# A change to a kernel

A Trainium2 kernel in Tile for eight cores. Each change is traced through the code before it is run; then its result is given, and at the end why.

## The inputs

From the reference program:

~~~python
kernel_name = 'mk_seq_postln_d1_jaxref_r4_67778f'
~~~

The reference program's inputs, by name, type and shape, before any split over the cores:

~~~text
L0_attn_x: bfloat16 [8, 512, 256]
L0_attn_Wqkv: bfloat16 [256, 768]
L0_attn_Wo: bfloat16 [256, 256]
L0_attn_bo: bfloat16 [256]
L0_ffn_ln1_w: bfloat16 [256]
L0_ffn_ln1_b: bfloat16 [256]
L0_ffn_w_qkv: bfloat16 [256, 768]
L0_ffn_w_proj: bfloat16 [256, 256]
L0_ffn_ln2_w: bfloat16 [256]
L0_ffn_ln2_b: bfloat16 [256]
L0_ffn_gate_w: bfloat16 [256, 8]
L0_ffn_gate_b: bfloat16 [8]
L0_ffn_w1: bfloat16 [8, 256, 1024]
L0_ffn_w2: bfloat16 [8, 1024, 256]
~~~

## The kernel

This version passes the check below. Parts that the changes do not touch are left out, as marked.

~~~python
import math
import numpy as np
import concourse.bass as bass
from concourse import mybir
from concourse.libnrt import PhysicalAddress, get_dma_mask_from_physical, logical_to_physical_core_id
A = mybir.ActivationFunctionType
ALU = mybir.AluOpType
AX = mybir.AxisListType
BF = mybir.dt.bfloat16
FP = mybir.dt.float16
F32 = mybir.dt.float32
I32 = mybir.dt.int32
T, D, H, HD, E, HID = 512, 256, 16, 16, 8, 1024
NT = T // 128
CORES = ("core_a", "core_b", "hbm")
def input_shard_spec():
    return {"L0_attn_x": (CORES, None, None)}
def _tables():
    half = HD // 2
    inv = 1.0 / 10000.0 ** (np.arange(half, dtype=np.float32) / np.float32(half))
    tok = np.arange(T, dtype=np.float32).reshape(128, NT).T.reshape(-1)
    ang = tok[None, :] * inv[:, None]
    c, s = np.cos(ang), np.sin(ang)
    ct = np.concatenate([c, c], 0)
    st = np.concatenate([-s, s], 0)
    return np.concatenate([np.tile(ct, (8, 1)), np.tile(st, (8, 1))], 1).astype(np.float32)
def kernel(tc, ins, outs):
# ... lines 28 to 33 left out
    rev = np.tile(E - np.arange(E, dtype=np.float32), (128, 1))
# ... lines 35 to 38 left out
    iota_d = nc.inline_tensor(np.concatenate([np.tile(0.0 + np.arange(T), (128, 1)), eye], 1).astype(np.float16), name="iota_d")
    EPS = 1e-5
    with tc.sbuf_pool(name="w", bufs=1) as wp:
        mats = wp.tile([128, 3, 128], BF, name="mats")
        nc.sync.dma_start(out=mats[:, 0:2], in_=mats_d[:, 0:256].rearrange("p (a b) -> p a b", a=2))
        x = wp.tile([128, NT, D], BF, name="x")
        xv = ins["L0_attn_x"][0].rearrange("(p t) d -> p t d", t=NT)
        nc.scalar.dma_start(out=x[:, 0:2], in_=xv[:, 0:2])
        wqkv = wp.tile([128, 2, 3 * D], BF, name="wqkv")
# ... lines 48 to 50 left out
        rope = wp.tile([128, 2, T], BF, name="rope")
        nc.scalar.dma_start(out=x[:, 2:4], in_=xv[:, 2:4])
        nc.sync.dma_start(out=rope[:], in_=rope_d[:].rearrange("p (a b) -> p a b", a=2))
        eyef = wp.tile([128, 142], F32, name="eyef")
# ... lines 55 to 58 left out
        iotah = wp.tile([128, T + 128], FP, name="iotah")
        nc.sync.dma_start(out=iotah[:], in_=iota_d[:])
        iota, eyeh = iotah[:, 0:T], iotah[:, T:T + 128]
        wo = wp.tile([128, 2, D], BF, name="wo")
        nc.sync.dma_start(out=wo[:], in_=ins["L0_attn_Wo"][:, :].rearrange("(k p) n -> p k n", p=128))
        bo = wp.tile([128, D], BF, name="bo")
        nc.sync.dma_start(out=bo[:], in_=ins["L0_attn_bo"][:].rearrange("(o n) -> o n", o=1).to_broadcast([128, D]))
        lnrow = wp.tile([8, 128], BF, name="lnrow")
        for i, n in enumerate(("ln1_w", "ln1_b", "ln2_w", "ln2_b")):
            nc.sync.dma_start(out=lnrow[2 * i:2 * i + 2, :], in_=ins["L0_ffn_" + n][:].rearrange("(k p) -> k p", p=128))
        wqkv2 = wp.tile([128, 2, 3 * D], BF, name="wqkv2")
        nc.sync.dma_start(out=wqkv2[:], in_=ins["L0_ffn_w_qkv"][:, :].rearrange("(k p) n -> p k n", p=128))
        wpj = wp.tile([128, 2, D], BF, name="wpj")
        nc.sync.dma_start(out=wpj[:], in_=ins["L0_ffn_w_proj"][:, :].rearrange("(k p) n -> p k n", p=128))
        gw = wp.tile([128, 2, E], BF, name="gw")
        nc.sync.dma_start(out=gw[:], in_=ins["L0_ffn_gate_w"][:, :].rearrange("(k p) n -> p k n", p=128))
        gb = wp.tile([1, E], BF, name="gb")
        nc.sync.dma_start(out=gb[:], in_=ins["L0_ffn_gate_b"][:].rearrange("(o n) -> o n", o=1))
        w1 = wp.tile([128, E, 2, HID], BF, name="w1")
        w2 = wp.tile([128, E, 8, D], BF, name="w2")
        for e in range(E):
            nc.sync.dma_start(out=w1[:, e], in_=ins["L0_ffn_w1"][e].rearrange("(k p) h -> p k h", p=128))
            nc.sync.dma_start(out=w2[:, e], in_=ins["L0_ffn_w2"][e].rearrange("(k p) h -> p k h", p=128))
        pid = nc.sync.partition_id()
        nc.scalar.preload_act_table_set("natural_log_exp_and_others")
        eps = wp.tile([128, 2], F32, name="eps")
        nc.vector.memset(eps[:, 0:1], 1e-6)
        nc.vector.memset(eps[:, 1:2], EPS)
        mhalf = wp.tile([128, 4], F32, name="mhalf")
        nc.gpsimd.memset(mhalf[:], -0.5)
        onesr = wp.tile([1, 128], BF, name="onesr")
        nc.vector.memset(onesr[:], 1.0)
        onesb = wp.tile([128, 128], BF, name="onesb")
        nc.gpsimd.memset(onesb[:], 1.0)
        onesh = wp.tile([128, 128], FP, name="onesh")
        nc.gpsimd.memset(onesh[:], 1.0)
        onesm = wp.tile([128, 128], FP, name="onesm")
        nc.gpsimd.memset(onesm[:], 1.0 / D)
        one8 = wp.tile([128, E], F32, name="one8")
        nc.gpsimd.memset(one8[:], 1.0)
        cz = wp.tile([128, E + 1], F32, name="cz")
        nc.gpsimd.memset(cz[:], 0.0)
        vaug1, vaug2 = [], []
        for h in range(2):
            v_ = wp.tile([128, 2, H, 17], BF, name=f"vaug1_{h}")
            nc.gpsimd.memset(v_[:, :, :, 16:17], 1.0)
            vaug1.append(v_)
        for h in range(2):
            v_ = wp.tile([128, 2, H, 17], FP, name=f"vaug2_{h}")
            nc.gpsimd.memset(v_[:, :, :, 16:17], 1.0)
            vaug2.append(v_)
        wsw = wp.tile([128, 2, 2, 16, 2, 8], BF, name="wsw")
        wv4 = wqkv[:, :, 0:512].rearrange("p k (s h c i) -> p k s h c i", s=2, c=2, i=8)
        def swap(m, eng):
            hs = slice(8 * m, 8 * m + 8)
            for k in range(2):
                for c in range(2):
                    eng.tensor_copy(wsw[:, k, :, hs, c, :], wv4[:, k, :, hs, 1 - c, :])
        xb = wp.tile([128, NT, D], FP, name="xb")
        swap(0, nc.vector)
        swap(1, nc.gpsimd)
        nc.gpsimd.tensor_tensor(xb[:], x[:], bo[:].unsqueeze(1).to_broadcast([128, NT, D]), ALU.add)
        wsw2 = wsw[:].rearrange("p k s h c i -> p k (s h c i)")
        def forward(safe):
            a_cm, r_cm = tc.sbuf_pool(name="a", bufs=1), tc.sbuf_pool(name="r", bufs=3)
            ap = a_cm.__enter__()
            rp = r_cm.__enter__()
            rsum = ap.tile([128, 2, NT, H], F32, name="rsum")
            QUADS = [(m, par) for m in range(2) for par in range(2)]
            at_cm = tc.sbuf_pool(name="at", bufs=1)
            atp = at_cm.__enter__()
            x1 = atp.tile([128, NT, D], F32, name="x1")
            x2 = ap.tile([128, NT, D], F32, name="x2")
            x3 = ap.tile([128, NT, D], F32, name="x3")
            z2h = [ap.tile([128, 2, D], FP, name=f"z2h{h}") for h in range(2)]
            lnc = ap.tile([128, 8], F32, name="lnc")
            hT = [atp.tile([128, 2, 256], FP, name=f"hT{h}") for h in range(2)]
            xT = [atp.tile([128, 2, 256], BF, name=f"xT{h}") for h in range(2)]
            O1 = [atp.tile([128, 2, D], BF, name=f"O1_{h}") for h in range(2)]
            O2 = [atp.tile([128, 2, D], FP, name=f"O2_{h}") for h in range(2)]
            KQ = [[atp.tile([128, 2, 256], BF, name=f"k1_{m}{h}") for h in range(2)] for m in range(2)]
            KT = [[KQ[m][h][:, 0] for h in range(2)] for m in range(2)]
            QT = [[[atp.tile([128, 256], BF, name=f"q1_{m}{c}{h}") for h in range(2)] for c in range(2)] for m in range(2)]
            KT2 = [[atp.tile([128, 256], FP, name=f"k2_{m}{h}") for h in range(2)] for m in range(2)]
            QT2 = [[[atp.tile([128, 256], FP, name=f"q2_{m}{c}{h}") for h in range(2)] for c in range(2)] for m in range(2)]
            x1g = ap.tile([128, NT, E], F32, name="x1g")
            good = ap.tile([128, 5], F32, name="good")
            ghl = ap.tile([128, 2, 2, E], FP, name="ghl")
            cbt = ap.tile([128, E], F32, name="cbt")
            wg = ap.tile([128, 2, 2, E], FP, name="wg")
            ohb = ap.tile([128, NT, E], BF, name="ohb")
            ohl = ap.tile([128, NT, E], BF, name="ohl")
            yts = [ap.tile([128, 2, T], BF, name=f"yt{i}") for i in range(3)]
            ps_cm = tc.psum_pool(name="ps", bufs=3)
            psp = ps_cm.__enter__()
            pm_cm = tc.psum_pool(name="pm", bufs=1)
            pmp = pm_cm.__enter__()
            def misc(shape, dt=F32):
                return pmp.tile(shape, dt, tag="m", name="m", bufs=1)
            def one(tag, shape, dt=F32):
                return (psp if tag == "s" else pmp).tile(shape, dt, tag=tag, name=tag, **({} if tag == "s" else {"bufs": 1}))
            def scores(KT, QT, ai, m, par, qh, kp):
                ss = [psp.tile([128, 2, 2, 256], F32, tag="s", name="s") for _ in range(2)]
                for kk in range(2):
                    for g in range(4):
                        r = slice(32 * g, 32 * g + 32)
                        nc.tensor.matmul(ss[g // 2][:, g % 2, kk, :], KT[m][kp][r, kk * 128:(kk + 1) * 128], QT[m][par][qh][r, :], start=True, stop=True)
                out = []
                for u in range(2):
                    P = atp.tile([128, 2, 2, 256], BF, tag="P", name="P", bufs=18)
                    nc.scalar.activation(P[:], ss[u][:], A.Exp, scale=0.25)
                    out.append(P)
                return out
            def values(Ps, V, O, ai, m, par, qh):
                last = ai == 1 and qh == 1 and m == 1 and par == 1
                av = one("av", [128, 2, 4, 17])
                rec = rp.tile([128, 2, 4], F32, tag="rec", name="rec")
                Ov = O[qh][:].rearrange("p t (m g c i) -> p t m g c i", m=2, c=2, i=16)
                for tt in range(2):
                    for g in range(4):
                        h = m * 8 + 2 * g + par
                        for kt in range(NT):
                            nc.tensor.matmul(av[:, tt, g, :], Ps[kt // 2][g // 2][:, g % 2, kt % 2, tt * 128:(tt + 1) * 128], V[kt // 2][:, kt % 2, h, :], start=(kt == 0), stop=(kt == NT - 1))
                    if last:
                        nc.vector.reciprocal(rec[:, tt], av[:, tt, :, 16])
                        nc.vector.tensor_tensor(Ov[:, tt, m, :, par, :], av[:, tt, :, 0:16], rec[:, tt, :].unsqueeze(2).to_broadcast([128, 4, 16]), ALU.mult)
                    if tt == 0:
                        yield
                if not last:
                    nc.vector.reciprocal(rec[:], av[:, :, :, 16])
                for tt in range(0 if last else 2):
                    nc.vector.tensor_tensor(Ov[:, tt, m, :, par, :], av[:, tt, :, 0:16], rec[:, tt, :].unsqueeze(2).to_broadcast([128, 4, 16]), ALU.mult)
                den = rsum[:, ai].rearrange("p t (m c g) -> p t m c g", m=2, c=2)[:, 2 * qh:2 * qh + 2, m, par, :]
                nc.vector.tensor_copy(den, av[:, :, :, 16])
                yield
            def rsqrt(outp, inp):
                nc.gpsimd.tensor_tensor(outp, inp, mhalf[:, 0:inp.shape[1]], ALU.pow)
            def stats(mv, src):
                st = rp.tile([128, 6], F32, tag="st", name="st")
                nc.vector.bn_stats(st[:], src)
                nc.vector.bn_aggr(mv, st[:])
            def norm(out, src, mv, r):
                nc.vector.tensor_scalar(out, src, mv, r, ALU.subtract, ALU.mult)
            def xtr(h, tag):
                m_ = one(tag, [128, 2, 2, 128], BF)
                for k in range(2):
                    for t in range(2):
                        nc.tensor.transpose(m_[:, k, t, :], x[:, 2 * h + t, k * 128:(k + 1) * 128], identb)
                nc.vector.tensor_copy(xT[h][:].rearrange("p a b -> p (a b)"), m_[:].rearrange("p k a b -> p (k a b)"))
            def prep(m, h, ta, tb):
# ... lines 209 to 216 left out
                sq = rp.tile([128, 2, 256], BF, tag="sq", name="sq")
                if m == 0:
                    nc.scalar.activation(sq[:], pA[:], A.Square)
                tt = rp.tile([128, 2, 2, 256], BF, tag="tt", name="tt")
                nc.vector.tensor_tensor(tt[:, 1], pB[:], rc[1], ALU.mult)
                nc.vector.tensor_tensor(tt[:, 0], pA[:], rc[0], ALU.mult)
                q = rp.tile([128, 2, 256], BF, tag="q", name="q")
# ... lines 224 to 228 left out
                l = rp.tile([128, 2, 256], F32, tag="l", name="l")
                nc.scalar.activation(l[:], ms[:], A.Ln, bias=eps[:, 0:1])
                rr = rp.tile([128, 2, 256], BF, tag="rr", name="rr")
                nc.scalar.activation(rr[:], l[:], A.Exp, scale=-0.5)
                kq = KQ[m][h]
                nc.vector.tensor_tensor(kq[:], q[:], rr[:], ALU.mult)
                for par in range(2):
                    nc.vector.tensor_scalar(QT[m][par][h][:], kq[:, 1], eyef[:, 128 + par:129 + par], None, ALU.mult)
                yield
            def vproj(h):
                mv_ = one(("m", "av")[h], [128, 2, D])
                for t in range(2):
                    for k in range(2):
                        nc.tensor.matmul(mv_[:, t, :], xT[h][:, k, t * 128:(t + 1) * 128], wqkv[:, k, 512:768], start=(k == 0), stop=(k == 1))
                nc.vector.tensor_copy(vaug1[h][:, :, :, 0:16], mv_[:].rearrange("p t (h i) -> p t h i", h=H))
            def gate_prep():
                m_ = misc([128, 8], BF)
                nc.tensor.transpose(m_[:], lnrow[:], mats[0:8, 0, 0:8])
                nc.vector.tensor_copy(lnc[:], m_[:])
                mt = misc([128, 2, 2, 128], BF)
                for k in range(2):
                    for c in range(2):
                        nc.tensor.transpose(mt[:, c, k, :], wpj[:, k, c * 128:(c + 1) * 128], identb)
                wt = rp.tile([128, 2, 2, 128], BF, tag="wt", name="wt", bufs=1)
                nc.vector.tensor_copy(wt[:], mt[:])
                gp = rp.tile([128, 2, 2, E], F32, tag="gp", name="gp", bufs=1)
                for k in range(2):
                    nc.vector.tensor_scalar(gp[:, 0, k, :], gw[:, k, :], lnc[:, 4 + k:5 + k], None, ALU.mult)
                    nc.vector.tensor_scalar(gp[:, 1, k, :], gw[:, k, :], lnc[:, 6 + k:7 + k], None, ALU.mult)
                gh = rp.tile([128, 2, 2, 2, E], FP, tag="gh", name="gh", bufs=1)
                nc.vector.tensor_copy(gh[:, 0], gp[:])
                nc.vector.tensor_tensor(gh[:, 1], gp[:], gh[:, 0], ALU.subtract)
                yield
                mg = misc([128, 2, E])
                for c in range(2):
                    for i in range(4):
                        nc.tensor.matmul(mg[:, c, :], (onesm, onesh)[c][:], gh[:, i // 2, c, i % 2, :], start=(i == 0), stop=(i == 3 and c == 0))
                nc.tensor.matmul(mg[:, 1, :], onesr[:], gb[:], start=False, stop=True)
                nc.vector.tensor_copy(cbt[:], mg[:, 1, :])
                gpp = rp.tile([128, 2, E], F32, tag="gpp", name="gpp", bufs=1)
# ... lines 269 to 271 left out
                nc.vector.tensor_tensor(ghl[:, 1], gpp[:], ghl[:, 0], ALU.subtract)
                yield
                mw = misc([128, 2, E])
                for k in range(2):
# ... lines 276 to 278 left out
                nc.vector.tensor_tensor(wg[:, 1], mw[:], wg[:, 0], ALU.subtract)
                yield
            def vproj2(qh, tag):
                mv_ = one(tag, [128, 2, D])
                for tt in range(2):
                    for k in range(2):
                        nc.tensor.matmul(mv_[:, tt, :], hT[qh][:, k, tt * 128:(tt + 1) * 128], wqkv2[:, k, 512:768], start=(k == 0), stop=(k == 1))
                nc.vector.tensor_copy(vaug2[qh][:, :, :, 0:16], mv_[:].rearrange("p t (h i) -> p t h i", h=H))
            def post1(qh):
                t0 = 2 * qh
                ta = "m" if qh == 0 else "av"
                u = misc([128, 2, D])
                nc.tensor.matmul(u[:].rearrange("p a b -> p (a b)"), eyeh, xb[:, t0:t0 + 2, :].rearrange("p a b -> p (a b)"), start=True, stop=False)
                yield
                mo = one("av", [128, 2, 2, 128], BF)
                for tt in range(2):
                    for k in range(2):
                        nc.tensor.transpose(mo[:, k, tt, :], O1[qh][:, tt, k * 128:(k + 1) * 128], identb)
                oT = rp.tile([128, 2, 2, 128], BF, tag="oT", name="oT")
                nc.vector.tensor_copy(oT[:], mo[:])
                yield
                for tt in range(2):
                    for k in range(2):
                        nc.tensor.matmul(u[:, tt, :], oT[:, k, tt, :], wo[:, k, :], start=False, stop=(tt == 1 and k == 1))
                mv = rp.tile([128, 2, 2], F32, tag="mv", name="mv")
                for tt in range(2):
                    stats(mv[:, tt, :], u[:, tt, :])
                vv = rp.tile([128, 4], F32, tag="vv", name="vv")
                rs = rp.tile([128, 4], F32, tag="rs", name="rs")
                nc.gpsimd.tensor_scalar(vv[:, 0:2], mv[:, :, 1], 1.0 + EPS, EPS * EPS, ALU.mult, ALU.add)
                rsqrt(rs[:, 0:2], vv[:, 0:2])
                nc.gpsimd.tensor_scalar(vv[:, 2:4], mv[:, :, 1], EPS, None, ALU.add)
                rsqrt(rs[:, 2:4], vv[:, 2:4])
                z = rp.tile([128, 2, D], FP, tag="z", name="z")
                for tt in range(2):
                    norm(z[:, tt, :], u[:, tt, :], mv[:, tt, 0:1], rs[:, tt:tt + 1])
                for tt in range(2):
                    norm(x1[:, t0 + tt, :], u[:, tt, :], mv[:, tt, 0:1], rs[:, 2 + tt:3 + tt])
                yield
                mz = one(ta, [128, 2, 2, 128], FP)
                for tt in range(2):
                    for k in range(2):
                        nc.tensor.transpose(mz[:, k, tt, :], z[:, tt, k * 128:(k + 1) * 128], eyeh)
                for k in range(2):
                    nc.vector.tensor_scalar(hT[qh][:, k, :], mz[:, k].rearrange("p a b -> p (a b)"), lnc[:, k:k + 1], lnc[:, 2 + k:3 + k], ALU.mult, ALU.add)
                yield
                for m in range(2):
                    ps = one("m" if m == 0 else ta, [128, 2, 256])
                    for s_ in range(2):
                        off = (1 - s_) * 256 + m * 128
                        for k in range(2):
                            nc.tensor.matmul(ps[:, s_, :], wqkv2[:, k, off:off + 128], hT[qh][:, k, :], start=(k == 0), stop=(k == 1))
                    nc.vector.tensor_copy(KT2[m][qh][:], ps[:, 0, :])
                    for par in range(2):
                        nc.vector.tensor_scalar(QT2[m][par][qh][:], ps[:, 1, :], eyef[:, 128 + par:129 + par], None, ALU.mult)
                    yield
                if qh == 1:
                    vproj2(1, "m")
                    yield
            def x1gate(qh):
                t0 = 2 * qh
                mx_ = misc([128, 2, 2, 128])
                for tt in range(2):
                    for k in range(2):
                        nc.tensor.transpose(mx_[:, k, tt, :], x1[:, t0 + tt, k * 128:(k + 1) * 128], identf)
                    if tt == 0:
                        yield
                xf = rp.tile([128, 2, 2, 2, 128], FP, tag="xf", name="xf", bufs=1)
                nc.vector.tensor_copy(xf[:, 0], mx_[:])
                nc.vector.tensor_tensor(xf[:, 1], mx_[:], xf[:, 0], ALU.subtract)
                yield
                ml = misc([128, 2, E])
                for tt in range(2):
                    for i, (k, a, b) in enumerate((k, a, b) for a, b in ((0, 0), (0, 1), (1, 0)) for k in range(2)):
                        nc.tensor.matmul(ml[:, tt, :], xf[:, a, k, tt, :], ghl[:, b, k, :], start=(i == 0), stop=(i == 5))
                nc.vector.tensor_copy(x1g[:, t0:t0 + 2, :], ml[:])
                yield
            def post2(qh):
                t0 = 2 * qh
                mv = rp.tile([128, 2, 2], F32, tag="mv", name="mv")
                rs = rp.tile([128, 4], F32, tag="rs", name="rs")
                def project(oT, u, lp, tt):
                    for k in range(2):
                        nc.tensor.matmul(u, oT(k), wpj[:, k, :], start=(k == 0), stop=(k == 1))
                    for i, (k, c) in enumerate(((0, 0), (1, 0), (0, 1), (1, 1))):
                        nc.tensor.matmul(lp[:, tt, :], oT(k), wg[:, c, k, :], start=(i == 0), stop=(i == 3))
                def resid(u, tt):
                    nc.vector.tensor_tensor(x2[:, t0 + tt, :], u, x1[:, t0 + tt, :], ALU.add)
                    stats(mv[:, tt, :], x2[:, t0 + tt, :])
                def finite():
                    if not safe:
                        nc.vector.tensor_scalar(good[:, 3 + qh:4 + qh], mv[:, 0, 1:2], mv[:, 1, 1:2], 1e30, ALU.add, ALU.is_lt)
                if qh == 0:
                    mo = misc([128, 2, 2, 128], FP)
                    for tt in range(2):
                        for k in range(2):
                            nc.tensor.transpose(mo[:, k, tt, :], O2[qh][:, tt, k * 128:(k + 1) * 128], eyeh)
                    oT = rp.tile([128, 2, 2, 128], FP, tag="oT2", name="oT2")
                    nc.vector.tensor_copy(oT[:], mo[:])
                    yield
                    u = misc([128, 2, D])
                    lp = one("av", [128, 2, E])
                    for tt in range(2):
                        project(lambda k: oT[:, k, tt, :], u[:, tt, :], lp, tt)
                    for tt in range(2):
                        resid(u[:, tt, :], tt)
                    finite()
                    vv = rp.tile([128, 4], F32, tag="vv", name="vv")
                    nc.gpsimd.tensor_scalar(vv[:, 0:2], mv[:, :, 1], EPS, None, ALU.add)
                    rsqrt(rs[:, 0:2], vv[:, 0:2])
                else:
                    oTs = []
                    for tt in range(2):
                        mo = psp.tile([128, 2, 128], FP, tag="s", name="s")
                        for k in range(2):
                            nc.tensor.transpose(mo[:, k, :], O2[qh][:, tt, k * 128:(k + 1) * 128], eyeh)
                        oTt = rp.tile([128, 2, 128], FP, tag=f"oT2{tt}", name=f"oT2{tt}", bufs=1)
                        if tt == 0:
                            nc.vector.tensor_copy(oTt[:], mo[:])
                        else:
                            nc.scalar.copy(oTt[:], mo[:])
                        oTs.append(oTt)
                    lp = one("av", [128, 2, E])
                    us = []
                    for tt in range(2):
                        u = psp.tile([128, D], F32, tag="s", name="s")
                        project(lambda k: oTs[tt][:, k, :], u[:], lp, tt)
                        us.append(u)
                    for tt in range(2):
                        resid(us[tt][:], tt)
                    finite()
                    yield
                    lv = rp.tile([128, 2], F32, tag="lv", name="lv", bufs=1)
                    nc.scalar.activation(lv[:], mv[:, :, 1], A.Ln, bias=eps[:, 1:2])
                    nc.scalar.activation(rs[:, 0:2], lv[:], A.Exp, scale=-0.5)
                l1 = rp.tile([128, 2, E], F32, tag="l1", name="l1")
                nc.vector.tensor_tensor(l1[:], lp[:], x1g[:, t0:t0 + 2, :], ALU.add)
                lg = rp.tile([128, 2, E], F32, tag="lg", name="lg")
                for tt in range(2):
                    nc.vector.scalar_tensor_tensor(lg[:, tt, :], l1[:, tt, :], rs[:, tt:tt + 1], cbt[:], ALU.mult, ALU.add)
                mx = rp.tile([128, 2], F32, tag="mx", name="mx")
                nc.vector.tensor_reduce(mx[:], lg[:], AX.X, ALU.max)
                oh = rp.tile([128, 2, E], F32, tag="oh", name="oh")
                for tt in range(2):
                    nc.vector.scalar_tensor_tensor(oh[:, tt, :], lg[:, tt, :], mx[:, tt:tt + 1], revc, ALU.is_ge, ALU.mult)
                mi = rp.tile([128, 2], F32, tag="mi", name="mi")
                nc.vector.tensor_reduce(mi[:], oh[:], AX.X, ALU.max)
                nc.vector.tensor_tensor(ohb[:, t0:t0 + 2, :], revc.unsqueeze(1).to_broadcast([128, 2, E]), mi[:].unsqueeze(2).to_broadcast([128, 2, E]), ALU.is_equal)
                nc.vector.tensor_tensor(ohl[:, t0:t0 + 2, :], revc.unsqueeze(1).to_broadcast([128, 2, E]), mi[:].unsqueeze(2).to_broadcast([128, 2, E]), ALU.is_lt)
                if qh == 0:
                    for tt in range(2):
                        norm(z2h[qh][:, tt, :], x2[:, t0 + tt, :], mv[:, tt, 0:1], rs[:, tt:tt + 1])
                else:
                    nmr = rp.tile([128, 2], F32, tag="nmr", name="nmr", bufs=1)
                    nc.vector.scalar_tensor_tensor(nmr[:], mv[:, :, 0], -1.0, rs[:, 0:2], ALU.mult, ALU.mult)
                    for tt in range(2):
                        nc.scalar.activation(z2h[qh][:, tt, :], x2[:, t0 + tt, :], A.Identity, bias=nmr[:, tt:tt + 1], scale=rs[:, tt:tt + 1])
                nc.gpsimd.tensor_tensor(x3[:, t0:t0 + 2, :], x2[:, t0:t0 + 2, :], x1[:, t0:t0 + 2, :], ALU.add)
                yield
            def sane(i, part):
                n = part.shape[1]
                ge = rp.tile([128, 4 * H], F32, tag="ge", name="ge", bufs=2)
                nc.vector.tensor_scalar(ge[:, 0:n], part, 1e-30, None, ALU.is_ge)
                nc.vector.scalar_tensor_tensor(ge[:, 0:n], part, 1e34, ge[:, 0:n], ALU.is_le, ALU.mult)
                nc.vector.tensor_reduce(good[:, i:i + 1], ge[:, 0:n], AX.X, ALU.min)
            def attend_max(ai):
                K_, Q_, V_, O_ = (KT, KT2)[ai], (QT, QT2)[ai], (vaug1, vaug2)[ai], (O1, O2)[ai]
                for h in range(H):
                    m, g, par = h // 8, (h % 8) // 2, h % 2
                    r = slice(32 * g, 32 * g + 32)
                    for half in range(2):
                        S = psp.tile([128, 2, 2, 256], F32, tag="s", name="s")
                        for tt in range(2):
                            for kp in range(2):
                                nc.tensor.matmul(S[:, tt, kp, :], Q_[m][par][half][r, tt * 128:(tt + 1) * 128], K_[m][kp][r, :], start=True, stop=True)
                        mx = rp.tile([128, 2, 2], F32, tag="smx", name="smx", bufs=2)
                        nc.vector.tensor_reduce(mx[:, 0, :], S[:].rearrange("p t a b -> p t (a b)"), AX.X, ALU.max)
                        nc.vector.tensor_scalar(mx[:, 1, :], mx[:, 0, :], -0.25, None, ALU.mult)
                        P = atp.tile([128, 2, 2, 256], BF, tag="P", name="P", bufs=18)
                        Pv = P[:].rearrange("p a b c -> p a (b c)")
                        for tt in range(2):
                            nc.scalar.activation(Pv[:, tt, :], S[:, tt].rearrange("p a b -> p (a b)"), A.Exp, bias=mx[:, 1, tt:tt + 1], scale=0.25)
                        pt = misc([128, 2, NT, 128], BF)
                        for tt in range(2):
                            for kt in range(NT):
                                nc.tensor.transpose(pt[:, tt, kt, :], Pv[:, tt, kt * 128:(kt + 1) * 128], identb)
                        PTs = atp.tile([128, 2, 2, 256], BF, tag="P", name="P", bufs=18)
                        Pt = PTs[:].rearrange("p a b (c d) -> p a (b c) d", c=2)
                        nc.vector.tensor_copy(Pt, pt[:])
                        av = one("av", [128, 2, 17])
                        for tt in range(2):
                            for kt in range(NT):
                                nc.tensor.matmul(av[:, tt, :], Pt[:, tt, kt, :], V_[kt // 2][:, kt % 2, h, :], start=(kt == 0), stop=(kt == NT - 1))
                        rec = rp.tile([128, 2], F32, tag="srec", name="srec", bufs=2)
                        nc.vector.reciprocal(rec[:], av[:, :, 16])
                        nc.vector.tensor_tensor(O_[half][:, :, h * 16:(h + 1) * 16], av[:, :, 0:16], rec[:].unsqueeze(2).to_broadcast([128, 2, 16]), ALU.mult)
            def drain(*gens):
                for g in gens:
                    for _ in g:
                        pass
            ET = mybir.EngineType
            if not safe:
                bk_cm = tc.block(schedule_with_timeline_sim=True)
                bk_cm.__enter__()
# ... lines 483 to 485 left out
            U = [(0, m, par, qh) for qh in range(2) for m, par in QUADS] + [(1, m, par, qh) for qh in range(2) for m, par in QUADS]
# ... lines 487 to 490 left out
            def pair(n):
                u, kp = order[n]
                ai, m, par, qh = U[u]
                Ps.setdefault(u, []).append(scores((KT, KT2)[ai], (QT, QT2)[ai], ai, m, par, qh, kp))
            AVG = {}
            def av(u):
                if u not in AVG:
                    ai, m, par, qh = U[u]
                    AVG[u] = values(Ps[u], (vaug1, vaug2)[ai], (O1, O2)[ai], ai, m, par, qh)
                return AVG[u]
            def step(g, n=1):
                for _ in range(n):
                    next(g, None)
            def clear():
                for y_ in yts:
                    nc.gpsimd.memset(y_[:], 0.0)
            def busy(to, n):
                for _ in range(n):
                    nc.tensor.matmul(to, onesb[:], rope[:, 0, :], start=True, stop=True)
            if safe:
                clear()
                xtr(0, "m")
                xtr(1, "av")
                drain(*[prep(m, h, "m", "av") for m in range(2) for h in range(2)])
                vproj(0)
                vproj(1)
                drain(gate_prep())
                attend_max(0)
                drain(post1(0), post1(1))
                vproj2(0, "av")
                attend_max(1)
                drain(x1gate(0), x1gate(1), post2(0), post2(1))
            else:
                xtr(0, "m")
                p00, p01 = prep(0, 0, "s", "s"), prep(0, 1, "s", "av")
                p10, p11, gp = prep(1, 0, "m", "av"), prep(1, 1, "m", "av"), gate_prep()
                c0, c1 = post1(0), post1(1)
                g0, g1, d0, d1 = x1gate(0), x1gate(1), post2(0), post2(1)
                step(p00, 2)
                xtr(1, "av")
                step(p00)
                step(p01, 3)
                step(p10, 2)
                fill = {
                    0: [(p11, 1)], 1: [(p11, 1), (p10, 1)], 2: [vproj], 3: [(p11, 1), vproj],
                    4: [0, 0, (gp, 1)], 5: [1, 1], 6: [(gp, 1)], 7: [(gp, 1), 2, 2],
                    8: [3, 3], 9: [(c0, 2)], 10: [(c0, 1)], 11: [4, 4],
                    12: [5, 5, (c0, 1)], 13: [(c0, 1)], 14: [(c0, 1)], 15: [6, 6, (c1, 1)],
                    16: ["v0", 7, 7], 17: [(c1, 1)], 18: [(c1, 1)], 19: [(c1, 2)],
                    20: [(c1, 1)], 21: [(c1, 1), (g0, 1)], 22: [(g0, 1), 8, 8], 23: [(g0, 1), 9, 9],
                    24: [10, 10], 25: [11, 11], 26: [(d0, 1)], 27: [(d0, 1)], 28: [(g1, 1), 12, 12], 29: [(g1, 1), 13, 13],
                    30: [(g1, 1)], 31: [14, 14, 15, 15, (d1, 2)],
                }
                vh = [0, 1]
                for n in range(32):
                    pair(n)
                    for f in fill[n]:
                        if f is vproj:
                            vproj(vh.pop(0))
                        elif f == "v0":
                            vproj2(0, "av")
                        elif isinstance(f, int):
                            step(av(f))
                        else:
                            step(*f)
                    if n == 11:
                        clear()
                    if n == 28:
                        sane(0, rsum[:, 0].rearrange("p t h -> p (t h)"))
                        sane(1, rsum[:, 1, 0:2, :].rearrange("p t h -> p (t h)"))
                sane(2, rsum[:, 1, 2:4, :].rearrange("p t h -> p (t h)"))
            mc = misc([128, NT + 2, E])
            def spread(w, oh, t, a, b, **kw):
                nc.tensor.matmul(mc[:, a:b, :], w, oh[:, t:t + 1, :].to_broadcast([128, b - a, E]), **kw)
            idle = psp.tile([128, T], F32, tag="s", name="s")
            for t in range(NT):
                if t == 2 and not safe:
                    busy(idle[:], 7)
                spread(onesb[:], ohl, t, 0, NT + 2, start=(t == 0), stop=False)
                spread(onesb[:], ohb, t, t + 2, NT + 2, start=False, stop=False)
                spread(trib, ohb, t, t + 1, t + 2, start=False, stop=(t == NT - 1))
            if not safe:
                ms_cm.__exit__(None, None, None)
                bk_cm.__exit__(None, None, None)
            mm_cm = tc.manual_schedule(engines={ET.PE, ET.DVE, ET.Activation, ET.Pool})
            mm_cm.__enter__()
            first = ap.tile([1, 1], FP, name="first")
            nc.scalar.activation(first[:], z2h[1][0:1, 1, 0:1], A.Gelu_apprx_tanh)
            sl8 = ap.tile([128, NT, E], F32, name="sl8")
            nc.vector.tensor_tensor(sl8[:], mc[:, 1:NT + 1, :], ohb[:], ALU.mult)
            slot = ap.tile([128, NT], F32, name="slot")
            nc.vector.tensor_reduce(slot[:], sl8[:], AX.X, ALU.add)
            cnt = ap.tile([1, 2, E], I32, name="cnt")
            nc.vector.tensor_copy(cnt[:, 1, :], mc[0:1, 0, :])
            size = ap.tile([1, E], F32, name="size")
# ... lines 586 to 589 left out
            at_cm.__exit__(None, None, None)
            mo_cm = tc.sbuf_pool(name="mo", bufs=1)
            mop = mo_cm.__enter__()
            def loads(et, row, lo):
                return nc.values_load_multi_w_load_instructions(cnt[0:1, row, :], engines=[et], min_val=lo, max_val=T, skip_runtime_bounds_check_because="counts of T rows and their partial sums")[1]
            def shapes(eng, vals, dims):
                rs_ = [eng.shape_register(i) for i in range(E)]
                for i in range(0, E, 4):
                    eng.move_shape(rs_[i:i + 4], [dims(v) for v in vals[i:i + 4]])
                return rs_
            obs = [mop.tile([128, D], BF, name=f"ob{t}") for t in range(NT)]
            ev = [mop.tile([128, 8, D], BF, name=f"ev{t}") for t in range(NT)]
            G8 = [list(range(8))]
            ys = mop.tile([128, 2, 2 * T], BF, name="ys")
            xs = mop.tile([128, 2, 2 * T], BF, name="xs")
            nc.gpsimd.memset(xs[:, :, T:2 * T], 0.0)
            xe = [mop.tile([128, 2, T], BF, name=f"xe{e}") for e in range(4)]
            x3h = mop.tile([128, NT, D], FP, name="x3h")
            nc.gpsimd.tensor_copy(x3h[:], x3[:])
            gm = mop.tile([128, 1], BF, name="gm")
            Pf = [mop.tile([128, T], BF, name=f"Pf{t}") for t in range(NT)]
            dg = [mop.tile([128, 2, 128], FP, name=f"dg{t}") for t in range(2)]
            slb = mop.tile([128, T], FP, name="slb")
            PT = mop.tile([128, NT, T], BF, name="PT")
            py_cm, ph_cm, pc_cm = (tc.psum_pool(name=n, bufs=1) for n in ("py", "ph", "pc"))
            pp = py_cm.__enter__()
            yp = [pp.tile([128, T], F32, name=f"yp{d}") for d in range(2)]
            pp = ph_cm.__enter__()
            hp = [pp.tile([128, 2, T], F32, name=f"hp{i}") for i in range(3)]
# ... lines 619 to 627 left out
            if not safe:
                fl = mop.tile([128, 16], BF, name="fl")
                fls = mop.tile([128, 8, 16], BF, name="fls")
# ... lines 631 to 638 left out
            def slices(*es):
                for e in es:
                    nc.vector.tensor_copy(xe[e % 4][:], xs[:, :, bass.ds(baseV[e], T)])
# ... lines 642 to 651 left out
            hb = [mop.tile([128, 8, T], BF, name=f"hb{i}") for i in range(2)]
            def up(e, mps):
                for mp in mps:
                    h = hp[(4 * e + mp) % 3]
                    for mi_ in range(2):
                        mt = 2 * mp + mi_
                        for k in range(2):
                            nc.tensor.matmul(h[:, mi_, :].shape_from_register(srP[e]), w1[:, e, k, mt * 128:(mt + 1) * 128], xe[e % 4][:, k, :].shape_from_register(srP[e]), start=(k == 0), stop=(k == 1))
                    nc.scalar.activation(hb[e % 2][:, 2 * mp:2 * mp + 2, :].shape_from_register(srA[e]), h[:].shape_from_register(srA[e]), A.Gelu_apprx_tanh)
            def down(e, d):
                for kh in range(8):
                    nc.tensor.matmul(yp[d][:].shape_from_register(srP[e]), w2[:, e, kh, d * 128:(d + 1) * 128], hb[e % 2][:, kh, :].shape_from_register(srP[e]), start=(kh == 0), stop=(kh == 7))
                nc.vector.tensor_copy(yts[e % 3][:, d, :].shape_from_register(srV[e]), yp[d][:].shape_from_register(srV[e]))
                if d == 1:
                    nc.vector.tensor_copy(ys[:, :, bass.ds(baseV[e], T)], yts[e % 3][:])
# ... lines 667 to 684 left out
            yy = [mop.tile([128, D], BF, name=f"yy{j}") for j in range(NT)]
            us = [pp.tile([128, D], F32, name=f"u{t}") for t in range(NT)]
            for t in range(NT):
                nc.tensor.matmul(us[t][:], eyeh, x3h[:, t, :], start=True, stop=False)
            for j in range(NT):
                y = pp.tile([128, D], BF, tag="c", name="c", bufs=2)
# ... lines 691 to 693 left out
            mv = mop.tile([128, NT, 2], F32, name="mvf")
            rs = mop.tile([128, NT], F32, name="rsf")
            lv = mop.tile([128, NT], F32, name="lvf")
            nmr = mop.tile([128, NT], F32, name="nmrf")
            def combine(t):
                for j in range(NT):
                    nc.tensor.matmul(us[t][:], PT[:, j, t * 128:(t + 1) * 128], yy[j][:], start=False, stop=(j == NT - 1))
                stats(mv[:, t, :], us[t])
            def rstd(t):
                nc.scalar.activation(lv[:, t:t + 1], mv[:, t, 1:2], A.Ln, bias=eps[:, 1:2])
                nc.scalar.activation(rs[:, t:t + 1], lv[:, t:t + 1], A.Exp, scale=-0.5)
            def finish(t):
                if t % 2 == 0:
                    norm(obs[t][:], us[t][:], mv[:, t, 0:1], rs[:, t:t + 1])
                else:
                    nc.vector.scalar_tensor_tensor(nmr[:, t:t + 1], mv[:, t, 0:1], -1.0, rs[:, t:t + 1], ALU.mult, ALU.mult)
                    nc.scalar.activation(obs[t][:], us[t][:], A.Identity, bias=nmr[:, t:t + 1], scale=rs[:, t:t + 1])
# ... lines 711 to 722 left out
            with tc.collective(replica_groups=G8, shared_outs=shared, sems=2 * NT) as cc:
# ... lines 724 to 728 left out
                else:
                    for arm in tc.SwitchCoreId([ET.Pool]):
# ... lines 731 to 737 left out
                        else:
                            cc.wait_entry_barrier(synchronizes=shared)
                            for t in range(NT):
                                for g, part in enumerate((range(1, 4), range(4, 8))):
                                    cc.wait_inc(cc.sems[2 * t + g], sum(bin(mask[q]).count("1") for q in part), acquire=[ev[t][:, part[0]:part[-1] + 1, :]])
            mm_cm.__exit__(None, None, None)
            def store(t, lo, hi):
                nc.sync.dma_start(out=ov[:, lo:hi, t, :], in_=ev[t][:, lo:hi, :] if lo else obs[t][:].unsqueeze(1))
# ... lines 746 to 762 left out
        bad = wp.tile([1, 1], I32, name="bad")
# ... lines 764 to 768 left out
~~~

## The check

Each version is built for the chip and then run in the instruction-level simulator with its race detector on. The run must end, and the outputs must be finite and agree with the reference within bounds. A version can fail by a data race, a semaphore race, a deadlock, NaN or inf, wrong values, a read of memory that it has not written, or a refusal by the build. The simulator fills memory that was never written with NaN and refuses most reads of bytes that still belong to an earlier tile. Tile gives a tile its slot at its first write; tiles of one tag take their slots in the order in which the code first writes them, while other ready work may be reordered; a deadlock over slots is found when the kernel is built.

## Change 1, to the kernel above

~~~diff
--- before.py
+++ after.py
@@ -81,7 +81,8 @@
             nc.sync.dma_start(out=w2[:, e], in_=ins["L0_ffn_w2"][e].rearrange("(k p) h -> p k h", p=128))
         pid = nc.sync.partition_id()
         nc.scalar.preload_act_table_set("natural_log_exp_and_others")
-        eps = wp.tile([128, 2], F32, name="eps")
+        eps = wp.tile([128, 3], F32, name="eps")
+        nc.vector.memset(eps[:, 2:3], EPS * EPS)
         nc.vector.memset(eps[:, 0:1], 1e-6)
         nc.vector.memset(eps[:, 1:2], EPS)
         mhalf = wp.tile([128, 4], F32, name="mhalf")
@@ -142,7 +143,7 @@
             KT2 = [[atp.tile([128, 256], FP, name=f"k2_{m}{h}") for h in range(2)] for m in range(2)]
             QT2 = [[[atp.tile([128, 256], FP, name=f"q2_{m}{c}{h}") for h in range(2)] for c in range(2)] for m in range(2)]
             x1g = ap.tile([128, NT, E], F32, name="x1g")
-            good = ap.tile([128, 5], F32, name="good")
+            good = ap.tile([128, 4 * NT * H + 2], BF, name="good")
             ghl = ap.tile([128, 2, 2, E], FP, name="ghl")
             cbt = ap.tile([128, E], F32, name="cbt")
             wg = ap.tile([128, 2, 2, E], FP, name="wg")
@@ -286,6 +287,7 @@
                 nc.vector.tensor_copy(vaug2[qh][:, :, :, 0:16], mv_[:].rearrange("p t (h i) -> p t h i", h=H))
             def post1(qh):
                 t0 = 2 * qh
+                fast = qh == 1 and not safe
                 ta = "m" if qh == 0 else "av"
                 u = misc([128, 2, D])
                 nc.tensor.matmul(u[:].rearrange("p a b -> p (a b)"), eyeh, xb[:, t0:t0 + 2, :].rearrange("p a b -> p (a b)"), start=True, stop=False)
@@ -305,30 +307,59 @@
                     stats(mv[:, tt, :], u[:, tt, :])
                 vv = rp.tile([128, 4], F32, tag="vv", name="vv")
                 rs = rp.tile([128, 4], F32, tag="rs", name="rs")
-                nc.gpsimd.tensor_scalar(vv[:, 0:2], mv[:, :, 1], 1.0 + EPS, EPS * EPS, ALU.mult, ALU.add)
-                rsqrt(rs[:, 0:2], vv[:, 0:2])
+                if fast:
+                    lv = rp.tile([128, 2], F32, tag="lv", name="lv", bufs=1)
+                    nc.scalar.activation(lv[:], mv[:, :, 1], A.Ln, scale=1.0 + EPS, bias=eps[:, 2:3])
+                    nc.scalar.activation(rs[:, 0:2], lv[:], A.Exp, scale=-0.5)
+                else:
+                    nc.gpsimd.tensor_scalar(vv[:, 0:2], mv[:, :, 1], 1.0 + EPS, EPS * EPS, ALU.mult, ALU.add)
+                    rsqrt(rs[:, 0:2], vv[:, 0:2])
                 nc.gpsimd.tensor_scalar(vv[:, 2:4], mv[:, :, 1], EPS, None, ALU.add)
                 rsqrt(rs[:, 2:4], vv[:, 2:4])
-                z = rp.tile([128, 2, D], FP, tag="z", name="z")
-                for tt in range(2):
-                    norm(z[:, tt, :], u[:, tt, :], mv[:, tt, 0:1], rs[:, tt:tt + 1])
+                zs = []
+                for tt in range(2):
+                    z = rp.tile([128, D], FP, tag=f"z{tt}", name=f"z{tt}", bufs=2)
+                    if fast and tt == 0:
+                        nmr = rp.tile([128, 1], F32, tag="nmz", name="nmz", bufs=1)
+                        nc.vector.scalar_tensor_tensor(nmr[:], mv[:, tt, 0:1], -1.0, rs[:, tt:tt + 1], ALU.mult, ALU.mult)
+                        nc.scalar.activation(z[:], u[:, tt, :], A.Identity, bias=nmr[:], scale=rs[:, tt:tt + 1])
+                    else:
+                        norm(z[:], u[:, tt, :], mv[:, tt, 0:1], rs[:, tt:tt + 1])
+                    zs.append(z)
                 for tt in range(2):
                     norm(x1[:, t0 + tt, :], u[:, tt, :], mv[:, tt, 0:1], rs[:, 2 + tt:3 + tt])
                 yield
-                mz = one(ta, [128, 2, 2, 128], FP)
-                for tt in range(2):
+                if fast:
+                    mzs = [one("s", [128, 2, 128], FP) for k in range(2)]
+                    for tt in range(2):
+                        for k in range(2):
+                            nc.tensor.transpose(mzs[k][:, tt, :], zs[tt][:, k * 128:(k + 1) * 128], eyeh)
+                    nc.scalar.activation(hT[qh][:, 0, :], mzs[0][:].rearrange("p a b -> p (a b)"), A.Identity, scale=lnc[:, 0:1], bias=lnc[:, 2:3])
+                    nc.vector.tensor_scalar(hT[qh][:, 1, :], mzs[1][:].rearrange("p a b -> p (a b)"), lnc[:, 1:2], lnc[:, 3:4], ALU.mult, ALU.add)
+                else:
+                    mz = one(ta, [128, 2, 2, 128], FP)
+                    for tt in range(2):
+                        for k in range(2):
+                            nc.tensor.transpose(mz[:, k, tt, :], zs[tt][:, k * 128:(k + 1) * 128], eyeh)
                     for k in range(2):
-                        nc.tensor.transpose(mz[:, k, tt, :], z[:, tt, k * 128:(k + 1) * 128], eyeh)
-                for k in range(2):
-                    nc.vector.tensor_scalar(hT[qh][:, k, :], mz[:, k].rearrange("p a b -> p (a b)"), lnc[:, k:k + 1], lnc[:, 2 + k:3 + k], ALU.mult, ALU.add)
-                yield
+                        nc.vector.tensor_scalar(hT[qh][:, k, :], mz[:, k].rearrange("p a b -> p (a b)"), lnc[:, k:k + 1], lnc[:, 2 + k:3 + k], ALU.mult, ALU.add)
+                yield
+                def project(out, off):
+                    for k in range(2):
+                        nc.tensor.matmul(out, wqkv2[:, k, off:off + 128], hT[qh][:, k, :], start=(k == 0), stop=(k == 1))
+                if fast:
+                    pk = [one("s", [128, 256]), one("av", [128, 256])]
+                    for m in range(2):
+                        project(pk[m][:], 256 + m * 128)
+                        nc.vector.tensor_copy(KT2[m][qh][:], pk[m][:])
+                    yield
                 for m in range(2):
                     ps = one("m" if m == 0 else ta, [128, 2, 256])
-                    for s_ in range(2):
-                        off = (1 - s_) * 256 + m * 128
-                        for k in range(2):
-                            nc.tensor.matmul(ps[:, s_, :], wqkv2[:, k, off:off + 128], hT[qh][:, k, :], start=(k == 0), stop=(k == 1))
-                    nc.vector.tensor_copy(KT2[m][qh][:], ps[:, 0, :])
+                    if not fast:
+                        project(ps[:, 0, :], 256 + m * 128)
+                    project(ps[:, 1, :], m * 128)
+                    if not fast:
+                        nc.vector.tensor_copy(KT2[m][qh][:], ps[:, 0, :])
                     for par in range(2):
                         nc.vector.tensor_scalar(QT2[m][par][qh][:], ps[:, 1, :], eyef[:, 128 + par:129 + par], None, ALU.mult)
                     yield
@@ -367,7 +398,7 @@
                     stats(mv[:, tt, :], x2[:, t0 + tt, :])
                 def finite():
                     if not safe:
-                        nc.vector.tensor_scalar(good[:, 3 + qh:4 + qh], mv[:, 0, 1:2], mv[:, 1, 1:2], 1e30, ALU.add, ALU.is_lt)
+                        nc.vector.tensor_scalar(good[:, 4 * NT * H + qh:4 * NT * H + qh + 1], mv[:, 0, 1:2], mv[:, 1, 1:2], 1e30, ALU.add, ALU.is_lt)
                 if qh == 0:
                     mo = misc([128, 2, 2, 128], FP)
                     for tt in range(2):
@@ -437,10 +468,8 @@
                 yield
             def sane(i, part):
                 n = part.shape[1]
-                ge = rp.tile([128, 4 * H], F32, tag="ge", name="ge", bufs=2)
-                nc.vector.tensor_scalar(ge[:, 0:n], part, 1e-30, None, ALU.is_ge)
-                nc.vector.scalar_tensor_tensor(ge[:, 0:n], part, 1e34, ge[:, 0:n], ALU.is_le, ALU.mult)
-                nc.vector.tensor_reduce(good[:, i:i + 1], ge[:, 0:n], AX.X, ALU.min)
+                nc.gpsimd.tensor_scalar(good[:, i:i + n], part, 1e-30, None, ALU.is_ge)
+                nc.gpsimd.tensor_scalar(good[:, i + n:i + 2 * n], part, 1e34, None, ALU.is_le)
             def attend_max(ai):
                 K_, Q_, V_, O_ = (KT, KT2)[ai], (QT, QT2)[ai], (vaug1, vaug2)[ai], (O1, O2)[ai]
                 for h in range(H):
@@ -536,9 +565,9 @@
                     4: [0, 0, (gp, 1)], 5: [1, 1], 6: [(gp, 1)], 7: [(gp, 1), 2, 2],
                     8: [3, 3], 9: [(c0, 2)], 10: [(c0, 1)], 11: [4, 4],
                     12: [5, 5, (c0, 1)], 13: [(c0, 1)], 14: [(c0, 1)], 15: [6, 6, (c1, 1)],
-                    16: ["v0", 7, 7], 17: [(c1, 1)], 18: [(c1, 1)], 19: [(c1, 2)],
-                    20: [(c1, 1)], 21: [(c1, 1), (g0, 1)], 22: [(g0, 1), 8, 8], 23: [(g0, 1), 9, 9],
-                    24: [10, 10], 25: [11, 11], 26: [(d0, 1)], 27: [(d0, 1)], 28: [(g1, 1), 12, 12], 29: [(g1, 1), 13, 13],
+                    16: [7, 7], 17: [(c1, 1)], 18: [(c1, 1)], 19: [(c1, 2)],
+                    20: ["v0", (c1, 1)], 21: [(c1, 1), (g0, 1)], 22: [(c1, 1), 8, 8], 23: [(g0, 1), 9, 9],
+                    24: [(g0, 1), 10, 10], 25: [11, 11], 26: [(d0, 1)], 27: [(d0, 1)], 28: [(g1, 1), 12, 12], 29: [(g1, 1), 13, 13],
                     30: [(g1, 1)], 31: [14, 14, 15, 15, (d1, 2)],
                 }
                 vh = [0, 1]
@@ -557,8 +586,8 @@
                         clear()
                     if n == 28:
                         sane(0, rsum[:, 0].rearrange("p t h -> p (t h)"))
-                        sane(1, rsum[:, 1, 0:2, :].rearrange("p t h -> p (t h)"))
-                sane(2, rsum[:, 1, 2:4, :].rearrange("p t h -> p (t h)"))
+                        sane(2 * NT * H, rsum[:, 1, 0:2, :].rearrange("p t h -> p (t h)"))
+                sane(3 * NT * H, rsum[:, 1, 2:4, :].rearrange("p t h -> p (t h)"))
             mc = misc([128, NT + 2, E])
             def spread(w, oh, t, a, b, **kw):
                 nc.tensor.matmul(mc[:, a:b, :], w, oh[:, t:t + 1, :].to_broadcast([128, b - a, E]), **kw)
~~~

### Trace

1. The diff, hunk by hunk.
 - `eps` grows to [128, 3]; column 2 is set to `EPS * EPS` by a vector memset.
 - `good` becomes [128, 4 * NT * H + 2] BF (258 columns).
 - `post1` gains `fast = qh == 1 and not safe`. It touches `lv`, `rs`, `z0`/`z1` in place of `z`, `nmz`, two "s" PSUM tiles `mzs`, and `pk` on "s" and "av"; the key projection becomes a phase of its own with a `yield`.
 - `finite` writes column 256 + qh of `good`.
 - `sane` moves to gpsimd and writes masks straight into `good`.
 - `fill` moves "v0" from 16 to 20, gives c1 a step at 22, and moves g0's later steps to 23 and 24.
 - The `sane` calls get new offsets.

2. `eps` column 2. `nc.vector.memset(eps[:, 2:3], EPS * EPS)` writes 1e-10 on all partitions before `forward` is traced. The Ln reads it as a [128, 1] fp32 bias, and `scale=1.0 + EPS` is an immediate. The Trainium skill's page on ScalarE gives func(scale * in + bias), so this is ln(var * (1 + EPS) + EPS²), the quantity gpsimd computed before; Exp with scale -0.5 then gives the inverse root. The values match.

3. Does `good` have a hole? The first call has n = 64: columns 0:64 and 64:128. The second has offset 128, n = 32: 128:160 and 160:192. The third has offset 192: 192:224 and 224:256. `finite` writes 256 and 257. All 258 columns are written once. The masks are 0 or 1, exact in bf16, and `rsum` and `good` lie in SBUF, which gpsimd may reach. The reader of `good` is in left-out lines, so its form is not judged.

4. Normalisation in the fast arm. For tt = 0, `nmr` = -mean * rs, and Identity gives u * rs + nmr, the same as subtract then multiply. `z0` and `z1` are [128, 256] FP, 512 bytes each, 2 slots each: 2048 bytes against 3 slots of 1024 before. `u` is read by ScalarE and VectorE in one bank; both accesses go through Tile's tracking, which serializes a same-bank pair of two engines. Nothing unordered remains here.

5. `mzs` and `pk`. The "s" tag has 3 slots, each sized by [128, 2, 2, 256] F32 = 4096 bytes, two banks; "m" and "av" take a bank each, 8 in all. `mzs[0]` and `mzs[1]` are first written in the order k = 0, 1 and need two of the three slots; earlier score tiles free theirs through Exp activations that need nothing later. `pk[0]` takes "s" next and `pk[1]` takes "av". Each is read by one vector copy. In the m loop only `ps[:, 1, :]` is written and only it is read, so no unwritten half is touched.

6. Step counts of c1. Fast yields: u (1), oT (2), norms (3), hT (4), keys (5), m = 0 queries (6), m = 1 queries (7), `vproj2(1, "m")` (8). The fill gives 15: 1, 17: 2, 18: 3, 19: 4 and 5, 20: 6, 21: 7, 22: 8. The total is eight, so all phases are traced. `vaug2[1]` is written at 22 ahead of `8, 8`, whose values read it; "v0" at 20 also precedes them. `KT2[1][1]` arrives at 19, earlier than before. `QT2[m][par][1]` arrives at 20 and 21, one trip later; the table `order` is left out, so which pair reads it first cannot be shown.

7. "av" across the move. At 19 `pk[1]`, at 20 the `vproj2(0, "av")` tile, at 21 `ps` for m = 1, at 22 the tile of unit 8. Each is written and copied out within one step before the next appears; unit 8's tile spans two calls of `step(av(8))`, both in fill 22. No interleaving on this tag.

8. "m" across the move, bufs = 1. Is any "m" tile open over a yield while another "m" tile is first written? `x1gate` opens `mx_ = misc([128, 2, 2, 128])`, transposes tt = 0, then `if tt == 0: yield`. Its second step transposes tt = 1 and copies `mx_` into `xf`.
 - Fill 20: c1's m = 0 `ps` on "m", copied out at once.
 - Fill 21: c1's m = 1 on "av"; then g0 step 1 writes `mx_[:, :, 0]`, taking the only "m" slot.
 - Fill 22: c1 step 8 runs `vproj2(1, "m")`, whose `mv_` asks for the "m" slot.
 - Fill 23: g0 step 2 transposes tt = 1 into `mx_` and reads it.
 So the code order is: open `mx_`, write `mv_`, finish `mx_`. Before the change c1's seventh step, the "m" `vproj2`, stood ahead of g0 at 21, and 22 began with g0's second step, so `mx_` closed with nothing on "m" between.

9. Can a scheduler escape this? `mv_` may take the slot only after the last access of `mx_`, namely the vector subtract at 23. That subtract needs the tt = 1 transposes, on TensorE, as are `mv_`'s matmuls. If TensorE's instructions may be reordered, the transposes (inputs `x1` and `identf`, both ready) go first and the wait ends. If TensorE is held to code order, `mv_`'s matmul stands before the transposes that free its slot, and neither can go.

10. Which holds? The fast arm closes with `ms_cm.__exit__(None, None, None)` beside the block's exit, and the next line opens `tc.manual_schedule(engines={ET.PE, ...})` as `mm_cm`. The opening of `ms_cm` is among the left-out lines 483 to 485, just after `ET = mybir.EngineType`. The name and the hand-laid `fill` table, with `busy` matmuls placed at a chosen point, indicate a manual order that includes PE; the printed lines do not prove it. In that order the cycle is closed and certain, independent of timing.

11. The same pattern for g1: steps at 28, 29 and 30, with only `av` units between, so "m" is not asked for there. d0 at 26 and 27 opens and copies its `misc` tiles within each step. Of g0, g1 and d0, only g0 is split by a foreign "m" tile.

12. Weighing. The arithmetic, the `good` columns, the "s" and "av" tiles and the step counts close. What stays is the single "m" slot: `mx_` half written at 21, `mv_` placed at 22, the rest of `mx_` at 23. With TensorE in code order the build should find a cycle over the slot, before anything is simulated. The only line of escape is a free reordering of TensorE, which the shape of the fast arm makes unlikely. A slot deadlock is forecast.

Verdict before the run: it deadlocks (chance of passing: 22 in 100).

### Result

The version deadlocked.

~~~text
concourse.bass_interp.DeadlockException: Deadlock detected!
Tile m_1182 (needed by I-1183, InstMatmult from kernel.py::286) is waiting for a slot of tag 'm' (without tag= or offset=, a tile's tag is its name) of pool 'pm' (bufs=1); all of that tag's slots are held by m_1165.
If the tiles on a line above must be live at the same time, raise bufs= for their tag or give some of them another tag.
Core 0, ins I-1184, InstMatmult from kernel.py::286 deadlocked waiting for instruction I-1183, InstMatmult from kernel.py::286 to start in instruction I-1184
Core 0, ins I-1185, InstMatmult from kernel.py::286 deadlocked waiting for instruction I-1184, InstMatmult from kernel.py::286 to start in instruction I-1185
Core 0, ins I-1187, InstTensorCopy from kernel.py::287 deadlocked waiting for instruction I-1184, InstMatmult from kernel.py::286 to complete in instruction I-1187
Core 0, ins I-1187, InstTensorCopy from kernel.py::287 deadlocked waiting for instruction I-1186, InstMatmult from kernel.py::286 to complete in instruction I-1187
Core 0, ins I-1190, InstMatmult from kernel.py::182 deadlocked waiting for instruction I-1186, InstMatmult from kernel.py::286 to start in instruction I-1190
Core 0, ins I-1191, InstMatmult from kernel.py::182 deadlocked waiting for instruction I-1190, InstMatmult from kernel.py::182 to start in instruction I-1191
Core 0, ins I-1192, InstMatmult from kernel.py::182 deadlocked waiting for instruction I-1187, InstTensorCopy from kernel.py::287 to complete in instruction I-1192
Core 0, ins I-1192, InstMatmult from kernel.py::182 deadlocked waiting for instruction I-1191, InstMatmult fro
~~~

## Trying a fix

Step 8 found it: `m_1165` is `mx_`, and `m_1182`, needed by I-1183 from line 286, is the `mv_` of `vproj2(1, "m")`. Bringing g0's first step after c1's last closes `mx_` undisturbed and keeps c1's new phases; step 11 clears g1.

~~~diff
--- before.py
+++ after.py
@@ -567,5 +567,5 @@
                     12: [5, 5, (c0, 1)], 13: [(c0, 1)], 14: [(c0, 1)], 15: [6, 6, (c1, 1)],
                     16: [7, 7], 17: [(c1, 1)], 18: [(c1, 1)], 19: [(c1, 2)],
-                    20: ["v0", (c1, 1)], 21: [(c1, 1), (g0, 1)], 22: [(c1, 1), 8, 8], 23: [(g0, 1), 9, 9],
+                    20: ["v0", (c1, 1)], 21: [(c1, 1)], 22: [(c1, 1), (g0, 1), 8, 8], 23: [(g0, 1), 9, 9],
                     24: [(g0, 1), 10, 10], 25: [11, 11], 26: [(d0, 1)], 27: [(d0, 1)], 28: [(g1, 1), 12, 12], 29: [(g1, 1), 13, 13],
                     30: [(g1, 1)], 31: [14, 14, 15, 15, (d1, 2)],
~~~

At 22 `mv_` is written and copied out before `mx_` is opened; 23 closes `mx_` and 24 writes `ml`. The three g0 steps remain, and `x1g` is still complete before d0 at 26. No tile or byte is added. What could still fail was hidden by the build error: the left-out reader of the wider `good`, or the left-out `order` against the later queries. Neither looks probable. Chance of passing: 83 in 100.

The patched version passed the check.

The pass confirms that the order of the `m` tiles was the fault, and that the left-out reader of `good` and the left-out `order` satisfy the check; the patched version was not run on a chip. The patch cures the fault and keeps the whole change. It gives up only the start of `x1gate(0)` in fill 21. Giving the last phase of c1 the other tag, as `vproj2(1, "av")`, would be another place to mend, untested.

## Why change 1 failed

A tag with one slot never frees when the last use of its holder, or an instruction which that use needs, stands behind the waiting write in a fixed order on one engine. Here the last use is the vector subtract from `mx_`; it needs the tt = 1 transposes, which stand behind the matmul of `mv_` on TensorE. The printed message breaks off before it lists those transposes, so their place is read from the code. The rule comes from the code and the message, in which the blocked matmul I-1190 from line 182, which writes another tile, waits for I-1186 from line 286 to start. Before the change, `vproj2(1, "m")` ran in fill 21 ahead of `(g0, 1)`, so `mx_` was opened after it.

On a chip. The build stops while the instructions are being ordered, so no program exists and nothing reaches a chip.

The trace in hindsight. The forecast was right. Steps 8 and 9 decided it. The recounts hold: eight steps of c1 (one each at 15, 17, 18, two at 19, one each at 20, 21, 22), 258 columns of `good`, and 6 + 1 + 1 = 8 PSUM banks.

Step 10 rested on the left-out opening of `ms_cm` and inferred that TensorE keeps code order; the message bears this out. The other closed steps agree with the pass of the patched version, which keeps the lines they cover outside `fill`. Whether `QT2` arrives in time, left open in step 6, is answered by that pass.

To carry over. When a hand-ordered interleaving of generators gains a phase or shifts a step, list for each tag every tile that stays open across a `yield`. Where a first write finds all slots of its tag held, check that nothing which the release of a slot needs stands behind that write in the fixed order. With one slot, a single open tile is enough to hold them all.
